# A change to a kernel

A Trainium2 kernel in raw Bass. Each change is traced through the code before it is run; then its result is given, and at the end why.

## The inputs

The reference program's inputs, by name, type and shape:

~~~text
x: float32 [6250, 64]
src: int32 [206250]
dst: int32 [206250]
edge_weight: float32 [206250]
L0_gnn_W1_rel: float32 [64, 64]
L0_gnn_W1_root: float32 [64, 64]
L0_gnn_b1: float32 [64]
L0_gnn_W2_rel: float32 [64, 64]
L0_gnn_W2_root: float32 [64, 64]
L0_gnn_b2: float32 [64]
L1_gnn_Qw0: float32 [64, 64]
L1_gnn_Qb0: float32 [64]
L1_gnn_Ww0: float32 [64, 128]
L1_gnn_Wb0: float32 [64]
L1_gnn_Qw1: float32 [64, 64]
L1_gnn_Qb1: float32 [64]
L1_gnn_Ww1: float32 [64, 128]
L1_gnn_Wb1: float32 [64]
L2_gnn_W1: float32 [64, 64]
L2_gnn_b1: float32 [64]
L2_gnn_W2: float32 [64, 64]
L2_gnn_b2: float32 [64]
L3_gnn_W1: float32 [128, 64]
L3_gnn_b1: float32 [64]
L3_gnn_W2: float32 [64, 64]
L3_gnn_b2: float32 [64]
~~~

## The kernel

This version passes the check below. Parts that the changes do not touch are left out, as marked.

~~~python
import numpy as np
import concourse.bass as bass
from concourse import mybir
from concourse.alu_op_type import AluOpType as ALU
F32, I32, BF16 = mybir.dt.float32, mybir.dt.int32, mybir.dt.bfloat16
ACT = mybir.ActivationFunctionType
AX = mybir.AxisListType
PE_ENGINE, ACT_ENGINE, DVE_ENGINE = (
    mybir.EngineType.PE, mybir.EngineType.Activation, mybir.EngineType.DVE)
P = 128
N_NODES, N_EDGES, D = 6250, 206250, 64
BLOCKS = -(-N_NODES // P)
COLS = -(-N_EDGES // P)
G, SLOTS = 8, 4
ROUND = G * SLOTS
TILES = -(-(COLS + BLOCKS) // ROUND) * ROUND
ROUNDS = TILES // ROUND
GROUPS = TILES // G
G0 = 13
ROUNDS0 = COLS // (G0 * SLOTS)
BK = ROUNDS
TCH = TILES // P
BANK = 512
PER_BANK, ACC = 7, 72
NBANK = BLOCKS // PER_BANK
LAST_PLACE = (NBANK - 1) * BANK + (PER_BANK - 1) * ACC
ROW = D + 1
PAD_NODE, PAD_LOW = 8191, 200.0
CH = 4
# ... lines 30 to 36 left out
ROWS = ["c1", "c2", "w0", "w1", "bi1", "bi2", "e1"]
class Steps:
    def __init__(self, engine, sem):
        self.engine, self.sem, self.n = engine, sem, 0
    def __call__(self, instruction):
        instruction.then_inc(self.sem, 1)
        self.n = self.n + 1
        self.engine.wait_ge(self.sem, self.n)
    def loop(self, count, each, body):
        first = self.n
        with self.engine.Fori(0, count) as i:
# ... lines 48 to 53 stand in the diff
    with ctx:
        def sb(name, shape, dt=F32):
            return ctx.enter_context(nc.sbuf_tensor(name, shape, dt))
        def sem(name):
            return ctx.enter_context(nc.semaphore(name))
        table = nc.dram_tensor("table", [P * BLOCKS, D], F32, kind="Internal").ap()
        slots_d = nc.dram_tensor("slots_d", [P * TILES, 3], F32, kind="Internal").ap()
        rows_d = nc.dram_tensor("rows_d", [P * TILES, ROW], F32, kind="Internal").ap()
        low_d = nc.dram_tensor("low_d", [TILES, P], F32, kind="Internal").ap()
        place_d = nc.dram_tensor("place_d", [3, TCH, P], I32, kind="Internal").ap()
        row_iota = sb("row_iota", [P, P])
        part_iota = sb("part_iota", [P, 1])
        block_iota = sb("block_iota", [P, BK])
        tile_iota = sb("tile_iota", [P, TCH])
        ident = sb("ident", [P, P])
        before = sb("before", [P, P])
        ones = sb("ones", [P, P])
        zeros = sb("zeros", [P, BANK])
        mats = sb("mats", [D, len(MATS), D])
        rows = sb("rows", [P, len(ROWS), D])
        qb = sb("qb", [D, 2])
# ... lines 75 to 80 stand in the diff
        w_raw = wide[:, 2 * COLS:3 * COLS]
        hotT = wide[:, 0:SLOTS * G * P].rearrange("p (s e) -> p s e", s=SLOTS)
        lowT = wide[:, SLOTS * G * P:].rearrange("p (s e) -> p s e", s=SLOTS)
# ... lines 84 to 87 left out
        low_turn = wide[:, 0:4 * P].rearrange("p (a e) -> p a e", e=P)
        pairs = wide[:, 0:BLOCKS * 2 * D].rearrange("p (b f) -> p b f", b=BLOCKS)
        sorting = sb("sorting", [P, 4, TILES])
        blk, member, run, rank = (sorting[:, k, :] for k in range(4))
# ... lines 92 to 100 stand in the diff
        pos = sb("pos", [P, TILES], I32)
        slots = sb("slots", [P, TILES, 3])
        gidx = sb("gidx", [P, TILES], I32)
        low = sb("low", [P, TILES])
        weight = sb("weight", [P, TILES])
        src_low = sb("src_low", [P, TILES])
# ... lines 107 to 115 left out
        ring = sb("ring", [P, SLOTS, G, ROW])
        hot = sb("hot", [P, SLOTS, G, P])
        h = hot[:, :, :, :].rearrange("p s g e -> p (s g e)")[:, 0:BLOCKS * D]
        idx_ring = sb("idx_ring", [P, SLOTS, G0], I32)
        rec_ring = sb("rec_ring", [P, SLOTS, G0, 3])
# ... lines 121 to 123 left out
        acc = ctx.enter_context(nc.psum_tensor("acc", [P, 8 * BANK], F32))
        spare = acc[:, NBANK * BANK:]
        def bank(k):
            return acc[:, k * BANK:(k + 1) * BANK]
# ... lines 128 to 132 left out
            return t.rearrange("p (k j f) -> p k j f", k=NBANK, j=PER_BANK)
        def mat(name):
            return mats[:, MATS.index(name), :]
# ... lines 136 to 142 stand in the diff
        map_loaded, recs_made, recs_staged = sem("map_loaded"), sem("recs_made"), sem("recs_staged")
        scattered = [sem(f"scattered{s}") for s in range(SLOTS)]
        slots_loaded, derived = sem("slots_loaded"), sem("derived")
        low_turned, low_copied, low_stored = sem("low_turned"), sem("low_copied"), [
            sem(f"low_stored{s}") for s in range(SLOTS)]
        rows_cleared = sem("rows_cleared")
        nodes_ready, turned, turned_out = sem("nodes_ready"), sem("turned"), sem("turned_out")
        q_sums, q_biased, q_ready = sem("q_sums"), sem("q_biased"), sem("q_ready")
        dense_sums, dense_out = sem("dense_sums"), sem("dense_out")
        table_stored = sem("table_stored")
        idx_staged, hot_ready, group_used = sem("idx_staged"), sem("hot_ready"), sem("group_used")
        gathered = [sem(f"gathered{s}") for s in range(SLOTS)]
        low_loaded = [sem(f"low_loaded{s}") for s in range(SLOTS)]
        rows_loaded = [sem(f"rows_loaded{s}") for s in range(SLOTS)]
        deg_summed = sem("deg_summed")
        pos2_made = sem("pos2_made")
        q_copied, edge_sums, edge_hidden = sem("q_copied"), sem("edge_sums"), sem("edge_hidden")
        msg_sums, msg_ready, tile_sums = sem("msg_sums"), sem("msg_ready"), sem("tile_sums")
        tile_added = sem("tile_added")
        root_in, root_out, done, stored = sem("root_in"), sem("root_out"), sem("done"), sem("stored")
        dve_step, act_step, pool_step = sem("dve_step"), sem("act_step"), sem("pool_step")
        CONV1, CONV2, MEAN1, MEAN2, TO_SRC, BY_SRC, EDGE = range(7)
# ... lines 165 to 175 stand in the diff
            sp.dma_start(bi_stack[0:D, :], mats_in[:, MATS.index("bi1"), :]).then_inc(in_weights, 16)
            sp.dma_start(bi_stack[D:2 * D, :], mats_in[:, MATS.index("bi2"), :]).then_inc(in_weights, 16)
            sp.dma_start(e2[0:D, :], mats_in[:, MATS.index("e2"), :]).then_inc(in_weights, 16)
# ... lines 179 to 186 stand in the diff
                sp.dma_start(wide_rows[:, j * ROUND * ROW:(j + 1) * ROUND * ROW], one_ring)\
                    .then_inc(rows_cleared, 16)
            def turn_map(n, which):
                sp.wait_ge(map_made, n + 1)
                with nc.allow_non_contiguous_dma(reason="a small table"):
                    for i, m in enumerate(which):
                        sp.dma_start(place_d[m].rearrange("c p -> p c"), map_i[:, m, :])\
                            .then_inc(map_stored, 16)
                    sp.wait_ge(map_stored, 32 if n == 0 else 48)
                for i, m in enumerate(which):
# ... lines 197 to 210 stand in the diff
            store_table(0)
            store_table(1)
            turn_map(1, (2,))
            store_table(2)
            store_table(3)
            def load_low(edge_pass, n):
                with sp.Fori(0, ROUNDS) as i:
                    for s in range(SLOTS):
                        sp.wait_ge(group_used, edge_pass * GROUPS + i * SLOTS + s + 1)
# ... lines 220 to 231 stand in the diff
                    sp.dma_start(ring[:, s, :, :].rearrange("p g w -> p (g w)"),
                                 wide_rows[:, bass.ds((i * ROUND + s * G) * ROW, G * ROW)])\
                        .then_inc(rows_loaded[s], 16)
            store_table(5)
            load_low(EDGE, 1)
            sp.wait_ge(done, 1)
            sp.dma_start(out, x[:, :]).then_inc(stored, 16)
            sp.wait_ge(stored, 16)
            sp.wait_ge(rows_cleared, 16 * ROUNDS)
        @block.gpsimd
        def _(pool):
            pool.iota(row_iota[:, :], [[1, P]], base=0, channel_multiplier=0,
                      allow_small_or_imprecise_dtypes=True).then_inc(iotas, 1)
            pool.iota(part_iota[:, :], [[1, 1]], base=0, channel_multiplier=1,
                      allow_small_or_imprecise_dtypes=True).then_inc(iotas, 1)
            pool.iota(block_iota[:, :], [[1, BK]], base=0, channel_multiplier=0,
# ... lines 248 to 263 stand in the diff
                with pool.Fori(0, ROUNDS) as i:
                    for s in range(SLOTS):
                        pool.wait_ge(idx_staged, first + i * SLOTS + s + 1)
                        pool.sem_inc(pool_step, 1)
                        for t in range(G):
                            pool.indirect_dma_start(
# ... lines 270 to 276 left out
            pool.wait_ge(rows_cleared, 16 * ROUNDS)
            first = STAGE_NO[TO_SRC] * GROUPS
            with pool.Fori(0, ROUNDS) as i:
                for s in range(SLOTS):
                    pool.wait_ge(idx_staged, first + i * SLOTS + s + 1)
                    pool.sem_inc(pool_step, 1)
                    for t in range(G):
# ... lines 284 to 290 stand in the diff
            step = Steps(act, act_step)
# ... lines 292 to 314 stand in the diff
                for c in range(CHUNKS + 1):
                    n = layer * CHUNKS + c
                    if c < CHUNKS:
                        cols = min(CH, BLOCKS - CH * c) * P
# ... lines 319 to 323 left out
                    if mid and c >= 1:
                        cols = min(CH, BLOCKS - CH * (c - 1)) * P
# ... lines 326 to 348 left out
            roots(2)
            roots(3)
            act.wait_ge(root_in, 5)
# ... lines 352 to 365 stand in the diff
            def edge_indices(n, at):
                act.wait_ge(group_used, EDGE * GROUPS + n + 1)
                nc.scalar.copy(idx_ring[:, at % SLOTS, 0:G], gidx[:, bass.ds(n * G, G)])\
                    .then_inc(idx_staged, 1)
            def edge_round(i, last):
                for s in range(SLOTS):
                    if not last or s + AHEAD < SLOTS:
                        edge_indices(i * SLOTS + s + AHEAD, s + AHEAD)
                    at = i * ROUND + s * G
                    _, of = nc.values_load_multi_w_load_instructions(
                        place[0:1, 1, bass.ds(at, G)], engines=(ACT_ENGINE,), min_val=0,
                        max_val=(BLOCKS - 1) * D, skip_runtime_bounds_check_because="counted blocks")
                    def copy_q(t):
                        if t >= 4:
                            act.wait_ge(edge_sums, at + t - 3)
                        nc.scalar.copy(q_now[:, t % 4, :], r[:, bass.ds(of[t], D)]).then_inc(q_copied, 1)
                    for t in range(3):
                        copy_q(t)
                    for t in range(G):
                        if t + 3 < G:
                            copy_q(t + 3)
                        act.wait_ge(edge_sums, at + t + 1)
                        if t >= 2:
                            act.wait_ge(msg_sums, at + t - 1)
# ... lines 390 to 393 left out
            with act.Fori(0, ROUNDS - 1) as i:
                edge_round(i, False)
            edge_round(ROUNDS - 1, True)
            roots(6)
        @block.vector
        def _(dve):
# ... lines 400 to 407 stand in the diff
            v.tensor_scalar(before[:, :], row_iota[:, :], part_iota[:, :], None, ALU.is_gt)\
                .then_inc(consts, 1)
# ... lines 410 to 436 stand in the diff
                step(v.tensor_tensor_scan(first_tile[:, :], total[:, :], total[:, :], 0.0, ALU.add, ALU.max))
                step(v.tensor_tensor(first_tile[:, :], first_tile[:, :], total[:, :], ALU.subtract))
                step(v.scalar_tensor_tensor(base[:, :], first_tile[:, :], float(P), spare[:, 0:BK],
                                            ALU.mult, ALU.add))
                step(v.tensor_tensor(
                    started, tile_iota[:, :].unsqueeze(2).to_broadcast([P, TCH, BLOCKS - 1]),
# ... lines 443 to 446 left out
                to = 0 if n == 0 else 2
                step(v.tensor_scalar(total_i[:, 0:TCH], map_f[:, :], 37.0, None, ALU.mult))
                step(v.tensor_scalar(total_i[:, 0:TCH], total_i[:, 0:TCH], 8, None, ALU.arith_shift_right))
                step(v.tensor_copy(total[:, 0:TCH], total_i[:, 0:TCH]))
                step(v.tensor_scalar(total[:, 0:TCH], total[:, 0:TCH], float(BANK - PER_BANK * ACC), None,
# ... lines 452 to 458 stand in the diff
                                     ALU.bitwise_and))
                step(v.tensor_copy(rank[:, 0:cols], pos[:, 0:cols]))
                step(v.tensor_scalar(pos[:, 0:cols], member[:, 0:cols].bitcast(I32), 7, None,
                                     ALU.arith_shift_right))
                step(v.tensor_copy(run[:, 0:cols], pos[:, 0:cols]))
                step(v.scalar_tensor_tensor(run[:, 0:cols], rank[:, 0:cols], float(TILES), run[:, 0:cols],
                                            ALU.mult, ALU.add))
# ... lines 466 to 489 stand in the diff
            step(v.tensor_copy(src_low[:, :], gidx[:, :]))
            step(v.tensor_scalar(gidx[:, :], pos[:, :], 7, None, ALU.arith_shift_right))
            step(v.tensor_copy(blk[:, :], gidx[:, :]))
            step(v.scalar_tensor_tensor(member[:, :], src_low[:, :], float(BLOCKS), blk[:, :],
# ... lines 494 to 499 stand in the diff
                for c in range(CHUNKS + 1):
                    if mid and c < CHUNKS:
                        cols = min(CH, BLOCKS - CH * c) * P
                        q = (layer - 2) * CHUNKS + c
                        dve.wait_ge(q_biased, q + 1)
                        v.scalar_tensor_tensor(qT[:, q % 2, 0:cols], qT[:, q % 2, 0:cols], SLOPE,
                                               qT[:, q % 2, 0:cols], ALU.mult, ALU.max).then_inc(q_ready, 1)
                    if c >= 1:
# ... lines 508 to 513 left out
                        if layer == 4:
# ... lines 515 to 517 left out
                            v.tensor_tensor(rv, rv, bias("bi2", n), ALU.add).then_inc(dense_out, 1)
# ... lines 519 to 533 left out
            def convolve(edge_pass, weighted=False, more=None, more_steps=0):
                each = more_steps + (SLOTS if weighted else 0)
                def body(i):
                    for s in range(SLOTS):
                        at = i * ROUND + s * G
                        dve.wait_ge(group_used, edge_pass * GROUPS + i * SLOTS + s + 1)
                        if edge_pass == CONV2:
                            v.tensor_tensor(
                                src_hot[:, s, :, :], row_iota[:, None, :].to_broadcast([P, G, P]),
                                src_low[:, bass.ds(at, G)].unsqueeze(2).to_broadcast([P, G, P]),
                                ALU.is_equal)
                            v.tensor_tensor(
                                src_blk[:, s, :, :],
                                block_iota[:, None, 0:BLOCKS].to_broadcast([P, G, BLOCKS]),
                                blk[:, bass.ds(at, G)].unsqueeze(2).to_broadcast([P, G, BLOCKS]),
                                ALU.is_equal)
                        hots(s, at, low[:, bass.ds(at, G)], weighted).then_inc(hot_ready, 1)
                    if more is not None:
                        more(i)
                step.loop(ROUNDS, each, body)
                dve.wait_ge(group_used, SLOTS + (edge_pass + 1) * GROUPS)
# ... lines 555 to 594 left out
            dve.wait_ge(in_weights, 16 * 7)
            v.tensor_tensor(edge_w[:, 0, :], mat("e1a"), mat("e1b"), ALU.subtract)
            step(v.tensor_copy(edge_w[:, 1, :], mat("e1b")))
# ... lines 598 to 612 stand in the diff
            ready()
            dense(2)
            convolve(MEAN1, weighted=True)
# ... lines 616 to 631 left out
            def turned_hots(n, i, s):
                dve.wait_ge(low_loaded[s], (n * ROUNDS + i + 1) * 16)
# ... lines 634 to 637 left out
            with dve.Fori(0, ROUNDS) as i:
                for s in range(SLOTS):
                    dve.wait_ge(rows_loaded[s], (i + 1) * 16)
                    dve.wait_ge(group_used, BY_SRC * GROUPS + i * SLOTS + s + 1)
                    hots(s, None, ring[:, s, :, D], False).then_inc(hot_ready, 1)
# ... lines 643 to 656 left out
            def messages(i, s):
                at = i * ROUND + s * G
                _, to = nc.values_load_multi_w_load_instructions(
                    place[0:1, 0, bass.ds(at, G)], engines=(DVE_ENGINE,), min_val=0, max_val=LAST_PLACE,
                    skip_runtime_bounds_check_because="counted blocks")
                for t in range(G + 1):
                    if t < G:
                        dve.wait_ge(msg_sums, at + t + 1)
                        v.tensor_scalar(msg[:, t % 4, 0:D], bank(2 + t % 2)[:, 0:D], 0.0,
                                        None, ALU.max).then_inc(msg_ready, 1)
                    if t >= 1:
                        dve.wait_ge(tile_sums, at + t)
# ... lines 669 to 671 left out
                        dve.wait_ge(tile_added, at + t + 2)
# ... lines 673 to 690 left out
        def _(pe):
            mm = nc.tensor.matmul
            pe.sem_inc(group_used, SLOTS)
            pe.wait_ge(consts, 6)
            def base_products(n):
                pe.wait_ge(counted, n + 1)
                mm(spare[:, 0:BK], before[:, :], count[:, :], start=True, stop=True)
# ... lines 698 to 710 stand in the diff
                mid = layer in (2, 3)
                width = 2 * D if layer == 4 else D
                lag = 2 if mid else 1
                pe.wait_ge(nodes_ready, layer + 1)
                for c in range(CHUNKS + lag):
                    n = layer * CHUNKS + c
                    if c < CHUNKS:
                        if n >= 2:
                            pe.wait_ge(turned_out, n - 1)
                        for t in range(min(CH, BLOCKS - CH * c)):
                            b = CH * c + t
                            last = mm(bank(n % 2)[0:width, t * P:(t + 1) * P],
                                      source[:, b * width:(b + 1) * width], ident[:, :],
                                      start=True, stop=True)
                        last.then_inc(turned, 1)
                    if mid and 1 <= c <= CHUNKS:
                        q = (layer - 2) * CHUNKS + c - 1
                        cols = min(CH, BLOCKS - CH * (c - 1)) * P
# ... lines 729 to 731 left out
                        mm(bank(2 + q % 2)[0:D, 0:cols], mat("q0" if layer == 2 else "q1"),
                           xT[0:D, (n - 1) % 3, 0:cols], start=True, stop=True).then_inc(q_sums, 1)
                    if c >= lag:
# ... lines 735 to 741 left out
                        for t in range(min(CH, BLOCKS - CH * (c - lag))):
# ... lines 743 to 757 left out
                            last = mm(right, *pairs_of[1], start=True, stop=True)
# ... lines 759 to 763 left out
            def blocks_of(which, at):
                _, values = nc.values_load_multi_w_load_instructions(
                    place[0:1, which, bass.ds(at, G)], engines=(PE_ENGINE,), min_val=0,
                    max_val=(BLOCKS - 1) * D if which == 1 else LAST_PLACE,
                    skip_runtime_bounds_check_because="counted blocks")
                return values
            def convolve(edge_pass):
                clear_sums()
                if edge_pass == CONV2:
                    mm(spare[:, 128:128 + BLOCKS], zeros[:, 0:P], zeros[:, 0:BLOCKS], start=True, stop=True)
                columns = ROW if edge_pass in (MEAN1, MEAN2) else D
                with pe.Fori(0, ROUNDS) as i:
                    for s in range(SLOTS):
                        at = i * ROUND + s * G
                        to = blocks_of(2 if edge_pass == BY_SRC else 0, at)
                        pe.wait_ge(hot_ready, edge_pass * GROUPS + i * SLOTS + s + 1)
                        if edge_pass != BY_SRC:
                            pe.wait_ge(gathered[s], (GATHER_NO[edge_pass] * ROUNDS + i + 1) * (G * 16))
                        for t in range(G):
                            if edge_pass == CONV2:
                                mm(spare[:, 128:128 + BLOCKS], src_hot[:, s, t, :], src_blk[:, s, t, :],
                                   start=False, stop=True, skip_group_check=True)
                            last = mm(acc[:, bass.ds(to[t], columns)], hot[:, s, t, :],
                                      ring[:, s, t, 0:columns],
                                      start=False, stop=True, skip_group_check=True)
                        last.then_inc(group_used, 1)
# ... lines 790 to 801 left out
            with pe.Fori(0, ROUNDS) as i:
                for s in range(SLOTS):
                    of = blocks_of(1, i * ROUND + s * G)
                    pe.wait_ge(hot_ready, TO_SRC * GROUPS + i * SLOTS + s + 1)
                    pe.wait_ge(idx_staged, STAGE_NO[TO_SRC] * GROUPS + i * SLOTS + s + 1 - SLOTS)
                    for t in range(G):
                        last = mm(bank(s)[:, t * D:(t + 1) * D], hotT[:, s, t * P:(t + 1) * P],
                                  y[:, bass.ds(of[t], D)], start=True, stop=True)
                    last.then_inc(group_used, 1)
# ... lines 811 to 814 left out
            with pe.Fori(0, ROUNDS) as i:
                for s in range(SLOTS):
                    at = i * ROUND + s * G
                    pe.wait_ge(hot_ready, EDGE * GROUPS + i * SLOTS + s + 1)
                    pe.wait_ge(gathered[s], (GATHER_NO[EDGE] * ROUNDS + i + 1) * (G * 16))
                    for t in range(G + 2):
                        if t < G:
                            pe.wait_ge(q_copied, at + t + 1)
                            if t >= 2:
                                pe.wait_ge(edge_hidden, at + t - 1)
# ... lines 825 to 828 left out
                        if 1 <= t <= G:
                            u = t - 1
                            pe.wait_ge(edge_hidden, at + u + 1)
                            if u >= 2:
                                pe.wait_ge(msg_ready, at + u - 1)
                            mm(bank(2 + u % 2)[:, 0:D], hT[:, u % 2, :], e2[:, :],
                               start=True, stop=True).then_inc(msg_sums, 1)
                        if t >= 2:
                            u = t - 2
                            pe.wait_ge(msg_ready, at + u + 1)
                            pe.wait_ge(tile_added, at + u + 1)
                            last = mm(bank(4 + u % 2)[:, 0:ROW], hot[:, s, u, :], msg[:, u % 4, :],
                                      start=True, stop=True)
                            if u < G - 1:
                                last.then_inc(tile_sums, 1)
                    last.then_inc(tile_sums, 1)
                    pe.sem_inc(group_used, 1)
_ORDER = ["x_in", "src_in", "dst_in", "w_in", "mats_in", "rows_in", "qb_in", "e2b_in"]
def kernel(**inputs):
    import concourse.bacc as bacc
# ... lines 849 to 857 stand in the diff
    by_name = {
        "c1_rel": a["L0_gnn_W1_rel"], "c1_root": a["L0_gnn_W1_root"],
        "c2_rel": a["L0_gnn_W2_rel"], "c2_root": a["L0_gnn_W2_root"],
# ... lines 861 to 884 left out
~~~

## The check

Each version is built for the chip and then run in the instruction-level simulator with its race detector on. The run must end, and the outputs must be finite and agree with the reference within bounds. A version can fail by a data race, a semaphore race, a deadlock, NaN or inf, wrong values, a read of memory that it has not written, or a refusal by the build. The simulator fills memory that was never written with NaN and refuses most reads of bytes that still belong to an earlier tile. The race detector takes semaphore waits and drains, with what follows from them, as order. Queue order serves between TensorE's matmuls and transposes, except in the row-tile case below; on another engine it does not order a compute instruction's write after an earlier compute instruction's read, whatever the distance. It also counts as data races, when nothing orders them, two engines on one PSUM bank and 32-partition quadrant, reads included; two matmuls from different row tiles of one tiling mode into one bank and quadrant; and two Pool instructions in which different Q7 cores both read or both write the same 16 partitions, the cores being counted from each operand's start partition. A wait on an engine's compute instruction covers its earlier compute instructions. Most reads of SBUF or PSUM bytes last written under another tensor's name are refused, padding included.

## Change 1, to the kernel above

~~~diff
--- before.py
+++ after.py
@@ -48,6 +48,7 @@
             self.n = first + i * each
             body(i)
         self.n = first + count * each
+ROWS_IN = TILES + 2
 def build(nc, x_in, src_in, dst_in, w_in, mats_in, rows_in, qb_in, e2b_in, out):
     from contextlib import ExitStack
     ctx = ExitStack()
@@ -75,6 +76,8 @@
         bi_stack = sb("bi_stack", [P, D])
         edge_w = sb("edge_w", [D, 2, D])
         e2 = sb("e2", [ROW, D])
+        def rectangle(rows):
+            return rows.rearrange("r e -> (r e)")[0:P * COLS].rearrange("(p j) -> p j", p=P)
         wide = sb("wide", [P, 2 * SLOTS * G * P])
         src_i = wide[:, 0:COLS].bitcast(I32)
         dst_i = wide[:, COLS:2 * COLS].bitcast(I32)
@@ -92,9 +95,19 @@
         edge_acc = sorting[:, :, :].rearrange("p a k -> p (a k)")[:, 0:NBANK * BANK]
         count = sb("count", [P, BK])
         total = sb("total", [P, BK])
+        totals = sb("totals", [P, BK])[:, :]
         total_i = sb("total_i", [P, BK], I32)
         base = sb("base", [P, BK])
         first_tile = sb("first_tile", [P, BK])
+        edge0 = sb("edge0", [P, TCH])
+        edge0_i = sb("edge0_i", [P, TCH], I32)
+        offset = sb("offset", [P, TCH])
+        row_of = sb("row_of", [P, TCH, 2], I32)
+        next_dst = sb("next_dst", [P, 1], I32)
+        next_blk = sb("next_blk", [P, 1])
+        shift = sb("shift", [P, 2, BK])
+        disorder = sb("disorder", [P, 1], I32)
+        window_out = sb("window_out", [P, SLOTS, 3, P])
         started = member[:, 0:TCH * (BLOCKS - 1)].rearrange("p (c b) -> p c b", c=TCH)
         map_f = sb("map_f", [P, TCH])
         map_i = sb("map_i", [P, 3, TCH], I32)
@@ -136,7 +149,15 @@
         def bias(name, n):
             i = ROWS.index(name)
             return rows[:, i:i + 1, :].to_broadcast([P, n, D])
-        in_edges, in_nodes, in_weights = sem("in_edges"), sem("in_nodes"), sem("in_weights")
+        in_dst, in_edges, in_nodes, in_weights = sem("in_dst"), sem("in_edges"), sem("in_nodes"), sem("in_weights")
+        fetched = [sem(f"fetched{s}") for s in range(SLOTS)]
+        rows_known, window_made, window_turned, window_laid = (
+            sem("rows_known"), sem("window_made"), sem("window_turned"), sem("window_laid"))
+        window_low_stored = [sem(f"window_low_stored{s}") for s in range(SLOTS)]
+        order_known, recs_cleared = sem("order_known"), sem("recs_cleared")
+        sent = [sem(f"sent{s}") for s in range(SLOTS)]
+        rank_turn = sem("rank_turn")
+        dve_sort_step = sem("dve_sort_step")
         iotas, consts, padded, pad_stored = sem("iotas"), sem("consts"), sem("padded"), sem("pad_stored")
         counted, base_sums, map_made, map_stored = (
             sem("counted"), sem("base_sums"), sem("map_made"), sem("map_stored"))
@@ -165,11 +186,19 @@
         GATHER_NO = {CONV1: 0, CONV2: 1, MEAN1: 2, MEAN2: 3, EDGE: 4}
         STAGE_NO = {CONV1: 0, CONV2: 1, MEAN1: 2, MEAN2: 3, TO_SRC: 4, EDGE: 5}
         ROOTS = 4 + 2
+        def unordered(engine):
+            engine.wait_ge(order_known, 1)
+            return engine.If(engine.value_load(disorder[0:1, 0:1], min_val=0, max_val=1) > 0)
         block = ctx.enter_context(nc.Block())
         @block.sync
         def _(sp):
-            for to, of in ((src_i, src_in), (dst_i, dst_in), (w_raw, w_in)):
-                sp.dma_start(to, of).then_inc(in_edges, 16)
+            for to, of in ((dst_i, dst_in), (src_i, src_in), (w_raw, w_in)):
+                sp.dma_start(to, rectangle(of)).then_inc(in_dst if of is dst_in else in_edges, 16)
+            sp.wait_ge(consts, 1)
+            with nc.allow_non_contiguous_dma(reason="one number for each partition"):
+                sp.dma_start(next_dst[0:P - 1, :],
+                             dst_in.rearrange("r e -> (r e)")[COLS:P * COLS]
+                             .rearrange("(p j) -> p j", j=COLS)[:, 0:1]).then_inc(in_dst, 16)
             sp.dma_start(mats[:, :, :], mats_in).then_inc(in_weights, 16)
             sp.dma_start(rows[:, :, :], rows_in.partition_broadcast(P)).then_inc(in_weights, 16)
             sp.dma_start(qb[:, :], qb_in).then_inc(in_weights, 16)
@@ -179,8 +208,6 @@
             sp.dma_start(e2[D:ROW, :], e2b_in).then_inc(in_weights, 16)
             sp.dma_start(x[:, :], x_in).then_inc(in_nodes, 16)
             sp.wait_ge(padded, 1)
-            sp.dma_start(slots_d.rearrange("(p k) w -> p (k w)", p=P),
-                         slots[:, :, :].rearrange("p k w -> p (k w)")).then_inc(pad_stored, 16)
             wide_rows = rows_d.rearrange("(p k) w -> p (k w)", p=P)
             one_ring = ring[:, :, :, :].rearrange("p s g w -> p (s g w)")
             for j in range(ROUNDS):
@@ -197,14 +224,26 @@
                     sp.dma_start(place[0:1, m, :], place_d[m].rearrange("c p -> (c p)").unsqueeze(0))\
                         .then_inc(map_loaded, 16)
             turn_map(0, (0, 1))
+            for c in range(TCH):
+                sp.wait_ge(window_made, c + 1)
+                sp.dma_start(low_d[c * P:(c + 1) * P, :], window_out[:, c % SLOTS, 1, :])\
+                    .then_inc(window_low_stored[c % SLOTS], 16)
             for s in range(SLOTS):
-                sp.wait_ge(scattered[s], ROUNDS0 * G0 * 16)
-            sp.dma_start(slots[:, :, :].rearrange("p k w -> p (k w)"),
-                         slots_d.rearrange("(p k) w -> p (k w)", p=P)).then_inc(slots_loaded, 16)
-            for c in range(TCH):
-                sp.wait_ge(low_copied, c + 1)
-                sp.dma_start(low_d[c * P:(c + 1) * P, :], low_turn[:, c % SLOTS, :])\
-                    .then_inc(low_stored[c % SLOTS], 16)
+                sp.wait_ge(window_low_stored[s], 16 * -(-(TCH - s) // SLOTS))
+            with unordered(sp):
+                sp.wait_ge(recs_cleared, 1)
+                sp.dma_start(slots_d.rearrange("(p k) w -> p (k w)", p=P),
+                             slots[:, :, :].rearrange("p k w -> p (k w)")).then_inc(pad_stored, 16)
+                for s in range(SLOTS):
+                    sp.wait_ge(scattered[s], ROUNDS0 * G0 * 16)
+                sp.dma_start(slots[:, :, :].rearrange("p k w -> p (k w)"),
+                             slots_d.rearrange("(p k) w -> p (k w)", p=P)).then_inc(slots_loaded, 16)
+                for c in range(TCH):
+                    sp.wait_ge(low_copied, c + 1)
+                    sp.dma_start(low_d[c * P:(c + 1) * P, :], low_turn[:, c % SLOTS, :])\
+                        .then_inc(low_stored[c % SLOTS], 16)
+                for s in range(SLOTS):
+                    sp.wait_ge(low_stored[s], 16 * -(-(TCH - s) // SLOTS))
             def store_table(layer):
                 sp.wait_ge(dense_out, CHUNKS * (layer + 1))
                 sp.dma_start(table.rearrange("(p b) f -> p (b f)", p=P), y).then_inc(table_stored, 16)
@@ -220,12 +259,10 @@
                         sp.dma_start(lowT[:, s, :],
                                      low_d[bass.ds(i * ROUND + s * G, G), :].rearrange("k e -> (k e)")
                                      .partition_broadcast(P)).then_inc(low_loaded[s], 16)
-            for s in range(SLOTS):
-                sp.wait_ge(low_stored[s], 16 * -(-(TCH - s) // SLOTS))
             sp.wait_ge(turned, CHUNKS * 5)
             load_low(TO_SRC, 0)
             for s in range(SLOTS):
-                sp.wait_ge(scattered[s], ROUNDS0 * G0 * 16 + ROUNDS * G * 16)
+                sp.wait_ge(sent[s], ROUNDS * G * 16)
             with sp.Fori(0, ROUNDS) as i:
                 for s in range(SLOTS):
                     sp.wait_ge(group_used, BY_SRC * GROUPS + i * SLOTS + s + 1)
@@ -248,16 +285,28 @@
                       allow_small_or_imprecise_dtypes=True).then_inc(iotas, 1)
             pool.iota(tile_iota[:, :], [[P, TCH]], base=0, channel_multiplier=1,
                       allow_small_or_imprecise_dtypes=True).then_inc(iotas, 1)
-            pool.wait_ge(pad_stored, 16)
-            with pool.Fori(0, ROUNDS0) as i:
-                for s in range(SLOTS):
-                    pool.wait_ge(recs_staged, i * SLOTS + s + 1)
-                    pool.sem_inc(pool_step, 1)
-                    for t in range(G0):
+            pool.wait_ge(rows_known, 1)
+            for c in range(TCH):
+                if c >= SLOTS:
+                    pool.wait_ge(window_made, c - SLOTS + 1)
+                for k, of in enumerate((src_in, dst_in, w_in)):
+                    for j in range(2):
+                        to = hot[:, c % SLOTS, 2 * k + j, :]
                         pool.indirect_dma_start(
-                            slots_d, bass.IndirectOffsetOnAxis(idx_ring[:, s, t:t + 1], 0),
-                            rec_ring[:, s, t, :], None, bounds_check=P * TILES - 1, oob_is_err=False
-                        ).then_inc(scattered[s], 16)
+                            to if of is w_in else to.bitcast(I32), None, of,
+                            bass.IndirectOffsetOnAxis(row_of[:, c, j:j + 1], 0)
+                        ).then_inc(fetched[c % SLOTS], 16)
+            with unordered(pool):
+                pool.wait_ge(pad_stored, 16)
+                with pool.Fori(0, ROUNDS0) as i:
+                    for s in range(SLOTS):
+                        pool.wait_ge(recs_staged, i * SLOTS + s + 1)
+                        pool.sem_inc(pool_step, 1)
+                        for t in range(G0):
+                            pool.indirect_dma_start(
+                                slots_d, bass.IndirectOffsetOnAxis(idx_ring[:, s, t:t + 1], 0),
+                                rec_ring[:, s, t, :], None, bounds_check=P * TILES - 1, oob_is_err=False
+                            ).then_inc(scattered[s], 16)
             def gather(edge_pass, stored_tables):
                 pool.wait_ge(table_stored, 16 * stored_tables)
                 first = STAGE_NO[edge_pass] * GROUPS
@@ -284,7 +333,7 @@
                         pool.indirect_dma_start(
                             rows_d, bass.IndirectOffsetOnAxis(idx_ring[:, s, t:t + 1], 0),
                             ring[:, s, t, :], None, bounds_check=P * TILES - 1, oob_is_err=False
-                        ).then_inc(scattered[s], 16)
+                        ).then_inc(sent[s], 16)
             gather(EDGE, 5)
         @block.scalar
         def _(act):
@@ -292,23 +341,29 @@
             def roots(n):
                 act.wait_ge(root_in, n + 1)
                 nc.scalar.activation(stat[:, 3, :], stat[:, 2, :], ACT.Sqrt).then_inc(root_out, 1)
-            act.wait_ge(recs_made, 1)
-            def stage_records(i, waits):
-                for s in range(SLOTS):
-                    at = i * SLOTS * G0 + s * G0
-                    if waits:
-                        act.wait_ge(scattered[s], i * (G0 * 16))
-                    nc.scalar.copy(idx_ring[:, s, :], pos[:, bass.ds(at, G0)])
-                    nc.scalar.copy(rec_ring[:, s, :, :], slots[:, bass.ds(at, G0), :])\
-                        .then_inc(recs_staged, 1)
-            stage_records(0, False)
-            with act.Fori(1, ROUNDS0) as i:
-                stage_records(i, True)
             for c in range(TCH):
-                act.wait_ge(low_turned, c + 1)
-                if c >= 4:
-                    act.wait_ge(low_stored[c % SLOTS], 16 * (c // SLOTS))
-                nc.scalar.copy(low_turn[:, c % 4, :], bank(c % 4)[:, 0:P]).then_inc(low_copied, 1)
+                act.wait_ge(window_turned, c + 1)
+                nc.scalar.copy(slots[:, c * P:(c + 1) * P, :],
+                               bank(c % 4)[:, 0:3 * P].rearrange("p (w k) -> p k w", w=3))\
+                    .then_inc(window_laid, 1)
+            with unordered(act):
+                act.wait_ge(recs_made, 1)
+                def stage_records(i, waits):
+                    for s in range(SLOTS):
+                        at = i * SLOTS * G0 + s * G0
+                        if waits:
+                            act.wait_ge(scattered[s], i * (G0 * 16))
+                        nc.scalar.copy(idx_ring[:, s, :], pos[:, bass.ds(at, G0)])
+                        nc.scalar.copy(rec_ring[:, s, :, :], slots[:, bass.ds(at, G0), :])\
+                            .then_inc(recs_staged, 1)
+                stage_records(0, False)
+                with act.Fori(1, ROUNDS0) as i:
+                    stage_records(i, True)
+                for c in range(TCH):
+                    act.wait_ge(low_turned, c + 1)
+                    if c >= SLOTS:
+                        act.wait_ge(low_stored[c % SLOTS], 16 * (c // SLOTS))
+                    nc.scalar.copy(low_turn[:, c % SLOTS, :], bank(c % 4)[:, 0:P]).then_inc(low_copied, 1)
             def dense(layer):
                 mid = layer in (2, 3)
                 width = 2 * D if layer == 4 else D
@@ -352,14 +407,18 @@
             nc.scalar.activation(stat[:, 3, :], stat[:, 2, :], ACT.Sqrt).then_inc(root_out, 1)
             dense(4)
             act.wait_ge(pos2_made, 1)
-            with act.Fori(0, ROUNDS) as i:
+            def send_rows(i, waits):
                 for s in range(SLOTS):
                     at = i * ROUND + s * G
                     act.wait_ge(group_used, SLOTS + TO_SRC * GROUPS + i * SLOTS + s + 1)
-                    act.wait_ge(scattered[s], ROUNDS0 * G0 * 16 + i * (G * 16))
+                    if waits:
+                        act.wait_ge(sent[s], i * (G * 16))
                     nc.scalar.copy(ring[:, s, :, 0:D], bank(s).rearrange("p (g f) -> p g f", g=G))
                     nc.scalar.copy(ring[:, s, :, D:ROW], src_low[:, bass.ds(at, G)].unsqueeze(2))
                     nc.scalar.copy(idx_ring[:, s, 0:G], pos[:, bass.ds(at, G)]).then_inc(idx_staged, 1)
+            send_rows(0, False)
+            with act.Fori(1, ROUNDS) as i:
+                send_rows(i, True)
             roots(5)
             dense(5)
             AHEAD = SLOTS - 1
@@ -400,8 +459,9 @@
             step = Steps(dve, dve_step)
             v = nc.vector
             dve.sem_inc(tile_added, 2)
+            v.memset(next_dst[:, :], PAD_NODE)
+            v.memset(zeros[:, :], 0.0).then_inc(consts, 1)
             dve.wait_ge(iotas, 4)
-            v.memset(zeros[:, :], 0.0).then_inc(consts, 1)
             v.memset(ones[:, :], 1.0).then_inc(consts, 1)
             v.tensor_scalar(ident[:, :], row_iota[:, :], part_iota[:, :], None, ALU.is_equal)\
                 .then_inc(consts, 1)
@@ -410,27 +470,24 @@
             v.memset(hT[D:ROW, :, :], 1.0).then_inc(consts, 1)
             v.memset(msg[:, :, :], 1.0).then_inc(consts, 1)
             step(v.memset(ring[:, :, :, 0:D], 0.0))
-            step(v.memset(ring[:, :, :, D:ROW], PAD_LOW))
-            v.memset(slots[:, :, 0:1], float(PAD_NODE))
-            v.memset(slots[:, :, 1:2], PAD_LOW)
-            v.memset(slots[:, :, 2:3], 0.0).then_inc(padded, 1)
-            def rank_block(b, cols):
+            v.memset(ring[:, :, :, D:ROW], PAD_LOW).then_inc(padded, 1)
+            def count_block(b, cols):
+                step(v.tensor_scalar(member[:, 0:cols], blk[:, 0:cols], block_iota[:, bass.ds(b, 1)],
+                                     None, ALU.is_equal, ALU.add, accum_out=count[:, bass.ds(b, 1)]))
+            COUNT_STEPS = 1
+            def rank_block(step, b, cols):
                 step(v.tensor_scalar(member[:, 0:cols], blk[:, 0:cols], block_iota[:, bass.ds(b, 1)],
                                      None, ALU.is_equal))
-                step(v.tensor_tensor_scan(run[:, 0:cols], member[:, 0:cols], member[:, 0:cols], 0.0,
-                                          ALU.add, ALU.max))
-                v.tensor_copy(count[:, bass.ds(b, 1)], run[:, cols - 1:cols])
+                step(v.tensor_tensor_scan(run[:, 0:cols], member[:, 0:cols], member[:, 0:cols],
+                                          base[:, bass.ds(b, 1)], ALU.add, ALU.max))
+                dve.sem_inc(rank_turn, 1)
                 step(v.copy_predicated(rank[:, 0:cols], member[:, 0:cols].bitcast(I32), run[:, 0:cols]))
             RANK_STEPS = 3
-            def add_base(b, cols):
-                step(v.tensor_scalar(member[:, 0:cols], blk[:, 0:cols], block_iota[:, bass.ds(b, 1)],
-                                     base[:, bass.ds(b, 1)], ALU.is_equal, ALU.mult))
-                step(v.tensor_tensor(rank[:, 0:cols], rank[:, 0:cols], member[:, 0:cols], ALU.add))
-            BASE_STEPS = 2
             def bases(n):
                 v.engine_nop().then_inc(counted, 1)
                 dve.wait_ge(base_sums, n + 1)
-                step(v.tensor_scalar(total[:, :], spare[:, 64:64 + BK], float(P - 1), None, ALU.add))
+                step(v.tensor_copy(totals, spare[:, 64:64 + BK]))
+                step(v.tensor_scalar(total[:, :], totals, float(P - 1), None, ALU.add))
                 step(v.tensor_copy(total_i[:, :], total[:, :]))
                 step(v.tensor_scalar(total_i[:, :], total_i[:, :], 7, None, ALU.arith_shift_right))
                 step(v.tensor_copy(total[:, :], total_i[:, :]))
@@ -452,7 +509,7 @@
                                      ALU.mult))
                 v.scalar_tensor_tensor(map_i[:, to, :], map_f[:, :], float(ACC), total[:, 0:TCH],
                                        ALU.mult, ALU.add).then_inc(map_made, 1)
-            def slot_numbers(cols):
+            def slot_numbers(step, cols):
                 step(v.tensor_scalar(rank[:, 0:cols], rank[:, 0:cols], -1.0, None, ALU.add))
                 step(v.tensor_copy(member[:, 0:cols].bitcast(I32), rank[:, 0:cols]))
                 step(v.tensor_scalar(pos[:, 0:cols], member[:, 0:cols].bitcast(I32), P - 1, None,
@@ -466,24 +523,78 @@
                 step(v.tensor_scalar(rank[:, 0:cols], blk[:, 0:cols], float(BLOCKS), 1e6, ALU.is_ge,
                                      ALU.mult))
                 return v.tensor_tensor(pos[:, 0:cols], run[:, 0:cols], rank[:, 0:cols], ALU.add)
-            dve.wait_ge(in_edges, 48)
-            step(v.memset(rank[:, :], 0.0))
+            dve.wait_ge(in_dst, 32)
             step(v.memset(count[:, :], 0.0))
             step(v.tensor_scalar(pos[:, 0:COLS], dst_i, 7, None, ALU.arith_shift_right))
             step(v.tensor_copy(blk[:, 0:COLS], pos[:, 0:COLS]))
-            step.loop(BLOCKS, RANK_STEPS, lambda b: rank_block(b, COLS))
+            step(v.tensor_scalar(next_dst[:, :], next_dst[:, :], 7, None, ALU.arith_shift_right))
+            step(v.tensor_copy(next_blk[:, :], next_dst[:, :]))
+            step(v.tensor_tensor(member[:, 0:COLS - 1], blk[:, 1:COLS], blk[:, 0:COLS - 1], ALU.is_lt))
+            step(v.tensor_tensor(member[:, COLS - 1:COLS], next_blk[:, :], blk[:, COLS - 1:COLS], ALU.is_lt))
+            step(v.tensor_reduce(count[:, BLOCKS:BLOCKS + 1], member[:, 0:COLS], AX.X, ALU.add))
+            step.loop(BLOCKS, COUNT_STEPS, lambda b: count_block(b, COLS))
             bases(0)
-            step.loop(BLOCKS, BASE_STEPS, lambda b: add_base(b, COLS))
-            step(slot_numbers(COLS))
-            dve.wait_ge(pad_stored, 16)
-            step(v.tensor_scalar(member[:, 0:COLS].bitcast(I32), dst_i, P - 1, None, ALU.bitwise_and))
-            v.tensor_copy(slots[:, 0:COLS, 0:1], src_i.unsqueeze(2))
-            v.tensor_copy(slots[:, 0:COLS, 1:2], member[:, 0:COLS].bitcast(I32).unsqueeze(2))
-            v.tensor_copy(slots[:, 0:COLS, 2:3], w_raw.unsqueeze(2)).then_inc(recs_made, 1)
+            starts, grows = shift[:, 0, :], shift[:, 1, :]
+            step(v.tensor_tensor_scan(starts, totals, totals, 0.0, ALU.add, ALU.max))
+            step(v.tensor_tensor(starts, starts, totals, ALU.subtract))
+            step(v.scalar_tensor_tensor(starts, first_tile[:, :], -float(P), starts, ALU.mult, ALU.add))
+            step(v.tensor_tensor(grows[:, 1:BLOCKS], starts[:, 1:BLOCKS], starts[:, 0:BLOCKS - 1],
+                                 ALU.subtract))
+            step(v.tensor_tensor(started, started,
+                                 shift[:, 1:2, 1:BLOCKS].to_broadcast([P, TCH, BLOCKS - 1]), ALU.mult))
+            step(v.tensor_reduce(edge0[:, :], started, AX.X, ALU.add))
+            step(v.scalar_tensor_tensor(edge0[:, :], tile_iota[:, :], float(P), edge0[:, :],
+                                        ALU.mult, ALU.add))
+            step(v.tensor_copy(edge0_i[:, :], edge0[:, :]))
+            step(v.tensor_scalar(row_of[:, :, 0], edge0_i[:, :], 7, None, ALU.arith_shift_right))
+            step(v.tensor_copy(edge0[:, :], row_of[:, :, 0]))
+            step(v.tensor_scalar(edge0_i[:, :], edge0_i[:, :], P - 1, None, ALU.bitwise_and))
+            step(v.tensor_copy(offset[:, :], edge0_i[:, :]))
+            v.tensor_scalar(row_of[:, :, 1], edge0[:, :], 1.0, None, ALU.add).then_inc(rows_known, 1)
+            for c in range(TCH):
+                s = c % SLOTS
+                part = [hot[:, s, j, :] for j in range(G)]
+                src2, dst2, w2, mask, wrong = part[1], part[3], part[5], part[6], part[7]
+                o_src, o_low, o_w = (window_out[:, s, k, :] for k in range(3))
+                dve.wait_ge(fetched[s], 96 * (c // SLOTS + 1))
+                step(v.tensor_scalar(mask, row_iota[:, :], offset[:, c:c + 1], None, ALU.is_ge))
+                if c >= SLOTS:
+                    dve.wait_ge(window_turned, c - SLOTS + 1)
+                    dve.wait_ge(window_low_stored[s], 16 * (c // SLOTS))
+                v.copy_predicated(src2, mask.bitcast(I32), part[0])
+                v.copy_predicated(w2, mask.bitcast(I32), part[4])
+                step(v.copy_predicated(dst2, mask.bitcast(I32), part[2]))
+                v.tensor_copy(o_src, src2.bitcast(I32))
+                v.tensor_copy(o_w, w2)
+                v.tensor_scalar(part[2].bitcast(I32), dst2.bitcast(I32), 7, None, ALU.arith_shift_right)
+                step(v.tensor_scalar(part[0].bitcast(I32), dst2.bitcast(I32), P - 1, None, ALU.bitwise_and))
+                step(v.tensor_scalar(wrong, part[2].bitcast(I32), map_f[:, c:c + 1], None, ALU.not_equal))
+                v.scalar_tensor_tensor(o_src, wrong, float(PAD_NODE), o_src, ALU.mult, ALU.max)
+                v.scalar_tensor_tensor(o_low, wrong, PAD_LOW, part[0].bitcast(I32), ALU.mult, ALU.max)\
+                    .then_inc(window_made, 1)
+            step(v.tensor_scalar(shift[:, 0, 0:1], totals[:, BLOCKS:BLOCKS + 1], 1.0, None, ALU.min))
+            v.tensor_copy(disorder[:, :], shift[:, 0, 0:1]).then_inc(order_known, 1)
+            dve.wait_ge(window_laid, TCH)
+            with unordered(dve):
+                sort_step = Steps(dve, dve_sort_step)
+                dve.wait_ge(in_edges, 32)
+                v.memset(slots[:, :, 0:1], float(PAD_NODE))
+                v.memset(slots[:, :, 1:2], PAD_LOW)
+                v.memset(slots[:, :, 2:3], 0.0).then_inc(recs_cleared, 1)
+                sort_step(v.memset(rank[:, :], 0.0))
+                sort_step.loop(BLOCKS, RANK_STEPS, lambda b: rank_block(sort_step, b, COLS))
+                sort_step(slot_numbers(sort_step, COLS))
+                dve.wait_ge(pad_stored, 16)
+                sort_step(v.tensor_scalar(member[:, 0:COLS].bitcast(I32), dst_i, P - 1, None,
+                                          ALU.bitwise_and))
+                v.tensor_copy(slots[:, 0:COLS, 0:1], src_i.unsqueeze(2))
+                v.tensor_copy(slots[:, 0:COLS, 1:2], member[:, 0:COLS].bitcast(I32).unsqueeze(2))
+                v.tensor_copy(slots[:, 0:COLS, 2:3], w_raw.unsqueeze(2)).then_inc(recs_made, 1)
+                dve.wait_ge(slots_loaded, 16)
+                dve.wait_ge(low_copied, TCH)
             dve.wait_ge(rows_cleared, 16 * ROUNDS)
             step(v.memset(ring[:, :, :, D:ROW], 1.0))
-            dve.wait_ge(slots_loaded, 16)
-            v.tensor_copy(low[:, :], slots[:, :, 1]).then_inc(derived, 1)
+            v.tensor_copy(low[:, :], slots[:, :, 1])
             v.tensor_copy(weight[:, :], slots[:, :, 2])
             step(v.tensor_copy(pos[:, :], slots[:, :, 0]))
             step(v.tensor_scalar(gidx[:, :], pos[:, :], P - 1, None, ALU.bitwise_and))
@@ -494,6 +605,7 @@
                                         ALU.mult, ALU.add))
             v.tensor_scalar(gidx[:, :], member[:, :], float(P * BLOCKS - 1), None, ALU.min)\
                 .then_inc(derived, 1)
+            step(v.memset(count[:, :], 0.0))
             step(v.memset(rank[:, :], 0.0))
             def dense(layer):
                 mid = layer in (2, 3)
@@ -598,15 +710,15 @@
             dve.wait_ge(in_nodes, 16)
             ready()
             dense(0)
-            convolve(CONV1, more=lambda i: rank_block(i, TILES), more_steps=RANK_STEPS)
+            convolve(CONV1, more=lambda i: count_block(i, TILES), more_steps=COUNT_STEPS)
             relu_sums()
             ready()
             dense(1)
             bases(1)
-            convolve(CONV2, more=lambda i: add_base(i, TILES), more_steps=BASE_STEPS)
+            convolve(CONV2, more=lambda i: rank_block(step, i, TILES), more_steps=RANK_STEPS)
             dve.wait_ge(deg_summed, 1)
             step(v.tensor_copy(dinv[:, :], spare[:, 128:128 + BLOCKS]))
-            step(slot_numbers(TILES))
+            step(slot_numbers(step, TILES))
             v.engine_nop().then_inc(pos2_made, 1)
             relu_sums()
             layer_norm(0)
@@ -698,13 +810,23 @@
                 mm(spare[:, 64:64 + BK], ones[:, :], count[:, :], start=True, stop=True)\
                     .then_inc(base_sums, 1)
             base_products(0)
-            pe.wait_ge(derived, 1)
             for c in range(TCH):
+                pe.wait_ge(window_made, c + 1)
                 if c >= 4:
-                    pe.wait_ge(low_copied, c - 3)
-                mm(bank(c % 4)[:, 0:P], low[:, c * P:(c + 1) * P], ident[:, :], start=True, stop=True)\
-                    .then_inc(low_turned, 1)
-            pe.wait_ge(low_copied, TCH)
+                    pe.wait_ge(window_laid, c - 3)
+                for k in range(3):
+                    last = mm(bank(c % 4)[:, k * P:(k + 1) * P], window_out[:, c % SLOTS, k, :], ident[:, :],
+                              start=True, stop=True)
+                last.then_inc(window_turned, 1)
+            pe.wait_ge(window_laid, TCH)
+            with unordered(pe):
+                pe.wait_ge(slots_loaded, 16)
+                for c in range(TCH):
+                    if c >= 4:
+                        pe.wait_ge(low_copied, c - 3)
+                    mm(bank(c % 4)[:, 0:P], slots[:, c * P:(c + 1) * P, 1], ident[:, :],
+                       start=True, stop=True).then_inc(low_turned, 1)
+                pe.wait_ge(low_copied, TCH)
             pe.wait_ge(in_weights, 16 * 7)
             pe.wait_ge(map_loaded, 32)
             def dense(layer, source):
@@ -849,9 +971,9 @@
     from concourse.bass_utils import run_bass_kernel_spmd
     a = {k: np.asarray(v) for k, v in inputs.items()}
     def edges(v, pad):
-        whole = np.full(P * COLS, pad, v.dtype)
+        whole = np.full(P * ROWS_IN, pad, v.dtype)
         whole[:N_EDGES] = v
-        return whole.reshape(P, COLS)
+        return whole.reshape(ROWS_IN, P)
     xs = np.zeros((P * BLOCKS, D), a["x"].dtype)
     xs[:N_NODES] = a["x"]
     ww = [a["L1_gnn_Ww0"], a["L1_gnn_Ww1"]]
~~~

### Trace

1. Hunks in order.
- `ROWS_IN = TILES + 2`, and the host pads edges to `[ROWS_IN, P]`.
- `rectangle` views that input as `[P, COLS]`.
- New SBUF tensors: `totals`, `edge0`, `edge0_i`, `offset`, `row_of`, `next_dst`, `next_blk`, `shift`, `disorder`, `window_out`.
- New semaphores: `in_dst`, `fetched`, `rows_known`, the window semaphores, `order_known`, `recs_cleared`, `sent`, `rank_turn`, `dve_sort_step`.
- `unordered(engine)` is a run-time `If` on `disorder`.
- SP: `dst_i` loads first under `in_dst`, `next_dst` is added, the window `low_d` stores are added, the old scatter moves into the `If`, and `low_stored` waits move there too.
- Pool: window gathers into `hot`; scatter in the `If`; the row scatter counts `sent`.
- ACT: window copies bank to `slots`; record staging in the `If`; `send_rows` peeled.
- DVE: counting, window selection, sorting in the `If`; one `derived` increment goes.
- PE: window transposes; the old low transposes in the `If`.

2. Constants. COLS = 1612, BLOCKS = 49, TILES = 1664, ROUNDS = 52, TCH = 13, ROUNDS0 = 31, ROWS_IN = 1666. Tile k starts at edge `P*k + starts[b]`, and `starts[b]` (edges before b minus 128 times first tile) is at most 0. The largest `row_of` is therefore 1663, and plus one 1664, below 1666. In bounds.

3. `next_dst`. DVE runs `v.memset(next_dst[:, :], PAD_NODE)` and then the zeros memset with `consts` +1; SP does `sp.wait_ge(consts, 1)` before its DMA over partitions 0 to 126. Partition 127 keeps 8191, block 63. `consts` still reaches 6 (zeros, ones, ident, before, hT, msg). `in_dst` gets 16 + 16, and `dve.wait_ge(in_dst, 32)` needs both. Closed by that full count.

4. Counting. `count[:, 49]` carries the descents; `base_products` sums it over partitions into `spare`, then `totals`. Only columns past block 48 of `first_tile` feel it, and `started` uses 48 boundaries. Can `total` be stale for the shift? `starts` is made from `totals`, which the later steps of `bases` do not overwrite. `started` is still in `member` when multiplied by `grows`. Each instruction here whose result a later DVE instruction reads goes through `step`.

5. Windows, c = 0, 4, 12. Pool issues six gathers of 16 into `fetched[s]`: 96 per visit. DVE waits 96, 192 and, for c = 12 on slot 0, 384. Pool for c = 4 waits `window_made` 1, the last DVE access to that slot. DVE for c = 4 waits `window_turned` 1 and `window_low_stored[0]` 16 before rewriting `window_out`. Within a window, `part[0]` is overwritten only after the `dst2` step, whose wait covers the earlier `src2` copy. `wrong` is rewritten after several steps. Ordered.

6. PSUM. PE for c = 4 waits `window_laid` 1, so ACT has finished bank 0; ACT for c waits `window_turned` c + 1. Each tile uses 384 of 512 columns. The transposed `(w k)` copy yields `slots[e, tile, w]`. No bank collision. DVE waits `window_laid` 13 before touching `slots`.

7. Values. A lane whose block differs from `map_f` gets source 8191 and low 200; low 200 matches no `row_iota`, so its leftover weight is harmless. `rank_block` starts the scan from `base`, replacing `add_base`; its three `step` calls match RANK_STEPS. Counts in CONV1 finish before `bases(1)`. Sound.

8. The removed `derived` increment: the printed `pe.wait_ge(derived, 1)` goes with it. Whether another wait stands in left-out ACT lines is not visible, so nothing is concluded.

9. Waits removed from the common path. Before, `dve.wait_ge(in_edges, 48)` stood unconditionally. Now `dve.wait_ge(in_edges, 32)` stands only inside `with unordered(dve):`. Who else waits on `in_edges`? No printed engine. Yet SP always issues the loads of `src_i` and `w_raw`: `sp.dma_start(to, rectangle(of)).then_inc(in_dst if of is dst_in else in_edges, 16)`. When the edges are sorted, `disorder` is 0, all five engines skip the branch, and no wait on `in_edges` runs.

10. Does anyone touch those bytes later? `w_raw = wide[:, 3224:4836]`, `src_i = wide[:, 0:1612]`. `lowT = wide[:, 4096:8192]`, so slot 0 of `lowT` is columns 4096 to 5119 and overlaps `w_raw` in 4096 to 4835. `load_low(TO_SRC, 0)` writes `lowT[:, 0, :]` after waits on `group_used` and `turned`. `pairs` and `hotT` also lie over both loads, though their writers are in left-out lines.

11. Could another wait imply completion? `next_dst` is issued later on the same SP queue and is waited for, but its 127 partitions put it on one DMA engine, and the Trainium skill, in the page "DMA: Bandwidth & Descriptors", states that completion is not FIFO per issuing engine and that two DMAs through the same engine are not ordered; the completion semaphore is the order. The window gathers read DRAM, not `wide`. So the `w_raw` write and the `lowT` write likely stay unordered on the sorted path.

12. The other path. With descents, DVE waits `in_edges` 32 and then produces `recs_made`; staging, scatter, `slots_loaded` and the low transposes follow, and DVE waits `slots_loaded` and `low_copied`. Later users of `wide` are ordered there. Trip counts fit: `scattered[s]` ends at 31*13*16 and `low_stored` matches its visits. The fault therefore needs sorted destinations, which the fast path is built for; the input's order is not printed.

13. Remaining places. `sent[s]`: round i waits i*128, SP finally 52*128; consistent. `low_d` is stored and awaited before the `If`, so `load_low` reads finished rows. `padded` follows both `ring` memsets.

14. Weighing. Counts, banks and values close. The one open place is the `in_edges` wait left only in the conditional branch, with `w_raw` and `src_i` loads into `wide` likely unordered against later writes such as `lowT`. On sorted edges a data race is expected; on unsorted ones the printed lines show no fault. The forecast is a data race.

Verdict before the run: it fails with a data race (chance of passing: 35 in 100).

### Result

The version passed the check.

## Why change 1 passed

A near version was refused by the build:

~~~text
ValueError: Your last dimension for dst_in ap.ap=[[1612, 127]] isn't contiguous! This results in O(n) DMAs for 1 element each. Fix or silence with `dma_start(..., allow_slow_non_contiguous=True)` or `with nc.allow_non_contiguous_dma(reason=...)`, which add [1, 1] padding
  line 1001, in kernel: build(nc, *args, out)
  line 192, in build: @block.sync
  line 197, in _: sp.dma_start(next_dst[0:P - 1, :],
~~~

From that version to this one:

~~~diff
--- before.py
+++ after.py
@@ -157,4 +157,5 @@
         order_known, recs_cleared = sem("order_known"), sem("recs_cleared")
         sent = [sem(f"sent{s}") for s in range(SLOTS)]
+        rank_turn = sem("rank_turn")
         dve_sort_step = sem("dve_sort_step")
         iotas, consts, padded, pad_stored = sem("iotas"), sem("consts"), sem("padded"), sem("pad_stored")
@@ -188,5 +189,5 @@
         def unordered(engine):
             engine.wait_ge(order_known, 1)
-            return engine.If_ne(engine.value_load(disorder[0:1, 0:1], min_val=0, max_val=1), 0)
+            return engine.If(engine.value_load(disorder[0:1, 0:1], min_val=0, max_val=1) > 0)
         block = ctx.enter_context(nc.Block())
         @block.sync
@@ -195,7 +196,8 @@
                 sp.dma_start(to, rectangle(of)).then_inc(in_dst if of is dst_in else in_edges, 16)
             sp.wait_ge(consts, 1)
-            sp.dma_start(next_dst[0:P - 1, :],
-                         dst_in.rearrange("r e -> (r e)")[COLS:P * COLS].rearrange("(p j) -> p j", j=COLS)
-                         [:, 0:1]).then_inc(in_dst, 16)
+            with nc.allow_non_contiguous_dma(reason="one number for each partition"):
+                sp.dma_start(next_dst[0:P - 1, :],
+                             dst_in.rearrange("r e -> (r e)")[COLS:P * COLS]
+                             .rearrange("(p j) -> p j", j=COLS)[:, 0:1]).then_inc(in_dst, 16)
             sp.dma_start(mats[:, :, :], mats_in).then_inc(in_weights, 16)
             sp.dma_start(rows[:, :, :], rows_in.partition_broadcast(P)).then_inc(in_weights, 16)
@@ -479,4 +481,5 @@
                 step(v.tensor_tensor_scan(run[:, 0:cols], member[:, 0:cols], member[:, 0:cols],
                                           base[:, bass.ds(b, 1)], ALU.add, ALU.max))
+                dve.sem_inc(rank_turn, 1)
                 step(v.copy_predicated(rank[:, 0:cols], member[:, 0:cols].bitcast(I32), run[:, 0:cols]))
             RANK_STEPS = 3
~~~

The result is a pass. The new access most likely to be refused is the `next_dst` load. It reads `dst_in.rearrange("r e -> (r e)")[COLS:P * COLS]` as `"(p j) -> p j"` and keeps `[:, 0:1]`: 127 numbers, 1612 apart. The near version issued it bare, and the builder's message names that pattern, `ap=[[1612, 127]]`, with a last dimension that is not contiguous. This version issues the same copy under `nc.allow_non_contiguous_dma(reason="one number for each partition")`, one of the two ways the message offers. The other differences, `rank_turn` with its `sem_inc` and the form of the `If`, are not what the message names, and whether they were also needed for the pass is not shown. The deciding rule comes from the message. The Trainium skill, in "DMA: Bandwidth & Descriptors", says such a last dimension lowers to one descriptor per element: a cost, and at 127 elements far below the limit of 65,535 descriptors per engine, above which a DMA never completes.

The data are right too: `v.memset(next_dst[:, :], PAD_NODE)` is followed by a `consts` increment, SP waits for it, and `dve.wait_ge(in_dst, 32)` needs both full DMA counts.

The run reported no race over `wide`. Which reason holds is not shown: the input's order is not printed. The pass settles nothing about that on a chip.

The trace in hindsight. Steps 9 and 10 read the printed lines rightly; steps 11 and 14 made the absent wait into an expected race. Step 11 said the `w_raw` write and the `lowT` write "stay unordered on the sorted path", using the chip's rule that completion is not FIFO. That rule is right for the chip, and the check's "A wait on an engine's compute instruction covers its earlier compute instructions" speaks of compute instructions, not of the loads that SP issues. Step 12 admitted that the fault needs sorted destinations, whose order is not printed, yet step 14 still ranked it above a pass. This passing version still has those lines; no chip run is shown.

Step 3 checked partitions and counts of the `next_dst` copy but never its source stride. The `[:, 0:1]` of rows of `COLS` and the enclosing `with` line show both the risk and its cure.

Step 4 is loose: the descents are in column 49, so `first_tile` is affected from column 50 on.

To carry over. When a change adds a DMA that picks one element per row of a DRAM tensor, check its last dimension for contiguity and look for the permission around it. Before calling a DMA race under this check, apply the check's stated ordering rule as well as the chip's.
